# A change to a kernel

A Trainium2 kernel in raw Bass. Each change is traced through the code before it is run; then its result is given, and at the end why.

## The inputs

From the reference program:

~~~python
kernel_name = 'mk_seq_postln_d1_jaxref_r8_12b81b'
~~~

The reference program's inputs, by name, type and shape:

~~~text
L0_attn_x: float32 [16, 512, 128]
L0_attn_W1_q: float32 [64, 256]
L0_attn_W2_q: float32 [64, 256]
L0_attn_W1_k: float32 [64, 128]
L0_attn_W2_k: float32 [64, 128]
L0_attn_Wv: float32 [128, 128]
L0_attn_bv: float32 [128]
L0_attn_Wo: float32 [128, 128]
L0_attn_bo: float32 [128]
L0_ffn_Wg_s: float32 [256, 128]
L0_ffn_Wu_s: float32 [256, 128]
L0_ffn_Wd_s: float32 [128, 256]
L0_ffn_Wg: float32 [8, 256, 128]
L0_ffn_Wu: float32 [8, 256, 128]
L0_ffn_Wd: float32 [8, 128, 256]
L0_ffn_Wr: float32 [8, 128]
L0_ffn_rb: float32 [8]
~~~

## The kernel

This version passes the check below. Parts that the changes do not touch are left out, as marked.

~~~python
import concourse.bass as bass
from concourse import mybir
from contextlib import ExitStack
FP32 = mybir.dt.float32
FP16 = mybir.dt.float16
I32 = mybir.dt.int32
ALU = mybir.AluOpType
ACT = mybir.ActivationFunctionType
AX = mybir.AxisListType
P = 128
T = 512
NT = T // P
H = 16
DH = P // H
HP = H // 4
LINE = 6
FEAT = 32
HH = 2 * H
SPLIT_UP = 1024.0
SCALE = 6.0 ** -0.5
NE = 8
# ... lines 22 to 26 left out
UNIT = 2 * P
CHUNK = 1024
NCHUNK = 5
# ... lines 30 to 48 left out
def block_program(nc, x, W1_q, W2_q, W1_k, W2_k, Wv, bv, Wo, bo, Wg_s, Wu_s, Wd_s, Wg, Wu, Wd, Wr, rb, out):
    NB = x.shape[0]
    ctx = ExitStack()
    with ctx:
# ... lines 53 to 56 left out
        def sem(name):
            return ctx.enter_context(nc.semaphore(name))
# ... lines 59 to 67 left out
        w_allT = sb1("w_allT", [P, 3 * P])
        w_prevT = sb1("w_prevT", [P, P])
# ... lines 70 to 75 left out
        xT = sb1("xT", [P, T + 1])
        p12 = sb1("p12", [P, 2, 2, NT, H, 4])
        v_aug = sb1("v_aug", [P, 2, NT, H, 32])
# ... lines 79 to 85 left out
        qkT = sb1("qkT", [P, 2, HP, 2, T], FP16)
        probs = sb1("probs", [P, 2, NCHUNK, CHUNK])
        oT_raw = sb1("oT_raw", [P, HP, T])
        rden = sb1("rden", [P, NT, H])
# ... lines 90 to 111 left out
        rmax = sb1("rmax", [P, 2, NT])
        rmin = sb1("rmin", [P, NT])
        slot_f = sb1("slot_f", [P, 2, NT])
        slot_i = sb1("slot_i", [P, 2, 2, NT], I32)
        place_i = sb1("place_i", [P, 2, NT], I32)
        NTOK = NB * T
        CAP = NTOK + UNIT
        TAIL = NE * CAP
        x1_dram = nc.dram_tensor("x1_scratch", (NB, T, P), FP32).ap()
        x1T_dram = nc.dram_tensor("x1T_scratch", (NB, P, 2, T), FP16).ap()
        rows_dram = nc.dram_tensor("rows_scratch", (TAIL + UNIT, ROW), FP32).ap()
        z_dram = nc.dram_tensor("z_scratch", (2 * NTOK, P), FP32).ap()
        S = [pb(f"S{i}", [P, CHUNK]) for i in range(2)]
        O = [pb(f"O{i}", [P, T]) for i in range(2)]
        W0 = pb("W0", [P, T])
        W1 = pb("W1", [P, T])
        W = [W0, W1]
# ... lines 129 to 135 stand in the diff
        o_read = sem("o_read")
        outT_full = sem("outT_full"); outT_read = sem("outT_read")
        oT_full = sem("oT_full"); oT_read = sem("oT_read")
        y_full = sem("y_full"); y_read = sem("y_read")
        var_done = sem("var_done"); rstd_done = sem("rstd_done")
        x1_done = sem("x1_done"); x1_out = [sem("x1_out0"), sem("x1_out1")]
        dve_step = sem("dve_step"); pool_step = sem("pool_step")
        xres_done = sem("xres_done"); parted = sem("parted"); pad_done = sem("pad_done"); split_done = sem("split_done")
        x1T_full = sem("x1T_full"); x1T_read = sem("x1T_read"); x1T_out = [sem("x1T_out0"), sem("x1T_out1")]
        logit_full = sem("logit_full"); logit_read = sem("logit_read"); tanh_done = sem("tanh_done")
        picks_done = sem("picks_done"); rank_full = sem("rank_full"); rank_read = sem("rank_read")
        rows_ready = sem("rows_ready"); rows_out = [sem("rows_out0"), sem("rows_out1")]; mate_done = sem("mate_done"); bv_spread = sem("bv_spread")
        loads = [
            (w_nat[0:64, 0, :], W1_q[:, 0:P]), (w_nat[64:128, 0, :], W1_k),
            (w_nat[0:64, 1, :], W2_q[:, 0:P]), (w_nat[64:128, 1, :], W2_k),
            (w_nat[:, 2, :], Wv), (w_nat[0:64, 3, :], W1_q[:, P:2 * P]), (w_nat[64:128, 3, :], W2_q[:, P:2 * P]),
            (w_nat[:, 4, :], Wo),
# ... lines 153 to 166 left out
        def routes(b):
            return not (isinstance(b, int) and b < 2)
        def sends(b):
            return not (isinstance(b, int) and b < 3)
        def ahead(b):
            return not (isinstance(b, int) and b + 2 >= NB)
        def products(dst, many, one):
            d = dst[:, :, :].rearrange("p (s h) l -> p s h l", s=2)
            q_many, k_many = (p12[:, many, s].rearrange("p t h c -> p (t h) c") for s in range(2))
            q_one, k_one = (p12[:, one, s].rearrange("p t h c -> p (t h) c") for s in range(2))
# ... lines 177 to 183 left out
        def _(sp):
# ... lines 185 to 189 left out
            def body(b, par, first, last):
# ... lines 191 to 210 left out
        def _(pool):
# ... lines 212 to 223 left out
            pool.memset(xT[:, 0:1], 0.0).then_inc(consts, 1)
            pool.memset(feat[:, :, :], 0.0).then_inc(consts, 1)
            pool.memset(v_aug[:, :, :, :, :], 0.0).then_inc(pool_step, 1)
            pool.wait_ge(pool_step, 3)
            for par in range(2):
                pool.memset(v_aug[:, par, :, :, DH:DH + 1].rearrange("p t h o -> p (t h) o"), 1.0)\
# ... lines 230 to 236 left out
                               pattern=[[1, P]], channel_multiplier=-1).then_inc(consts, 1)
            for e in range(NE):
                pool.memset(next_slot[:, e:e + 1], float(e * CAP)).then_inc(consts, 1)
            pool.memset(pad_rows[:, :, 0:P + 1], 0.0).then_inc(pad_done, 1)
            pool.memset(pad_rows[:, :, P + 1:P + 2].bitcast(I32), 2 * NTOK).then_inc(pad_done, 1)
            pool.wait_ge(pad_done, 2)
            for par in range(2):
                pool.dma_start(rows_dram[TAIL + par * P:TAIL + (par + 1) * P], pad_rows[:, par, :])\
                    .then_inc(rows_out[par], 16)
            def dispatch(c, par, tiles):
                if tiles[0] == 0:
                    pool.wait_ge(rows_ready, c + 1)
                    pool.sem_inc(parted, 1)
                for t in tiles:
                    for k in range(2):
                        pool.indirect_dma_start(
                            out=rows_dram, in_=xrow[:, par, t, k, :], in_offset=None,
# ... lines 254 to 260 stand in the diff
            def inv_std(c):
                pool.wait_ge(var_done, c + 1)
                pool.tensor_tensor(rstd[:, :], vareps[:, :], minus_half[:, :], ALU.pow).then_inc(rstd_done, 1)
            def mask(b, g, chunks=range(NCHUNK)):
                for c in chunks:
                    pool.wait_ge(s_exp, NCHUNK * HP * b + NCHUNK * g + c + 1)
                    pool.sem_inc(parted, 1)
                    for col, n, step in SQUARES[c]:
                        v = probs[:, g % 2, c, col:col + (n - 1) * step + P] if step == P or n == 1 else None
                        if v is None:
                            v = probs[:, g % 2, c, col:col + n * step].rearrange("p (n k) -> p n k", n=n)[:, :, 0:P]
                        else:
                            v = v.rearrange("p (n k) -> p n k", n=n)
                        pool.affine_select(out=v, in_=v, compare_op=ALU.is_ge, fill=0.0, base=0,
                                           pattern=[[0, n], [1, P]], channel_multiplier=-1).then_inc(masked, 1)
            line_products(0)
# ... lines 277 to 295 stand in the diff
            inv_std(NB - 1)
            dispatch(NB - 2, 0, range(NT))
            dispatch(NB - 1, 1, range(NT))
            for par in range(2):
                pool.wait_ge(rows_out[par], 2 * NT * 16 * NB // 2 + 16)
        NMASK = sum(len(v) for v in SQUARES.values())
        NPROD = 6
        @block.tensor
        def _(pe):
            pe.wait_ge(consts, CONSTS)
            pe.wait_ge(wts_in, 16 * len(loads))
            for j in range(5):
                if j >= 2:
                    pe.wait_ge(wT_read, j - 1)
                pe.transpose(W[j % 2][:, 0:P], w_nat[:, j, :], ident[:, :]).then_inc(wT_full, 1)
            def transpose_x(c, par):
                pe.wait_ge(xin_in[par], 16 * (c // 2 + 1) if isinstance(c, int) else 16 * ((c - par) // 2 + 1))
# ... lines 313 to 330 stand in the diff
                    pe.wait_ge(feat_done, c + 1)
                elif g >= 2 or isinstance(c, int) and c == 0:
                    pe.wait_ge(featT_read, HP * c + g - 1)
                for s in range(2):
                    for t in range(NT):
                        first = s * NT * H + t * H + 4 * g
                        mm = pe.transpose(w[:, s, t * P:(t + 1) * P],
                                          feat[:, first:first + 4, :].rearrange("p h f -> p (h f)"), ident16[:, :])
                mm.then_inc(featT_full, 1)
            MATES = len(BANK_MATE)
            mates = [0]
            def scores(b, par, g, chunks):
                if chunks[0] == 0:
                    mates[0] = 0
                for c in chunks:
                    n = NCHUNK * HP * b + NCHUNK * g + c
                    if not (isinstance(n, int) and n < 2):
                        pe.wait_ge(s_exp, n - 1)
                    if c == 0:
                        pe.wait_ge(featT_read, HP * b + g + 1)
                    for (j, kb), (cc, col) in PIECES.items():
                        if cc == c:
                            q = qkT[32 * j:32 * j + 32, par, g, 0, kb * P:T]
                            k = qkT[32 * j:32 * j + 32, par, g, 1, kb * P:(kb + 1) * P]
                            if (j, kb) in BANK_MATE:
                                mates[0] += 1
                                pe.wait_ge(mate_done, MATES * (HP * b + g) + mates[0])
                            mm = pe.matmul(S[(g + c) % 2][:, col:col + T - kb * P], k, q, start=True, stop=True)
                            if (j, kb) in BANK_MATE.values():
                                mm.then_inc(mate_done, 1)
                    mm.then_inc(s_full, 1)
            def weigh(b, par, g, blocks):
                n = HP * b + g
                if blocks[0] == 0:
                    pe.wait_ge(masked, NMASK * (n + 1))
                    if not (isinstance(n, int) and n < 2):
                        pe.wait_ge(o_read, n - 1)
                for kb in blocks:
                    for j in range(4):
                        c, col = PIECES[(j, kb)]
                        mm = pe.matmul(O[g % 2][32 * j:32 * j + 32, kb * P:T], v_aug[:, par, kb, 4 * g + j, :],
                                       probs[:, g % 2, c, col:col + T - kb * P], start=(kb == 0), stop=(kb == NT - 1),
                                       skip_group_check=True)
                if blocks[-1] == NT - 1:
                    mm.then_inc(pv_done, 1)
# ... lines 376 to 387 stand in the diff
                    mm = pe.transpose(W[(t + 1) % 2][:, g * P:(g + 1) * P], oT_raw[:, g, t * P:(t + 1) * P], ident[:, :])
                mm.then_inc(outT_full, 1)
            def transpose_o(c):
                pe.wait_ge(outT_read, NT * (c + 1))
                for t in range(NT):
                    mm = pe.transpose(W0[:, t * P:(t + 1) * P], o_tok[:, t, :], ident[:, :])
                mm.then_inc(oT_full, 1)
            def project_out(c):
                pe.wait_ge(oT_read, c + 1)
                for t in range(NT):
                    mm = pe.matmul(W0[:, t * P:(t + 1) * P], oT[:, t * P:(t + 1) * P], w_oT[:, :], start=True, stop=True)
                mm.then_inc(y_full, 1)
            pe.wait_ge(wT_read, 5)
            pe.wait_ge(bv_spread, 1)
            pe.matmul(W1[:, 0:P], bv_cols[:, :], w_oT[:, :], start=True, stop=True).then_inc(wT_full, 1)
# ... lines 403 to 411 stand in the diff
            transpose_x(1, 1)
# ... lines 413 to 419 stand in the diff
                for s in range(2):
                    for t in range(NT):
                        mm = pe.transpose(w[:, s, t * P:(t + 1) * P], halves[:, t, s * P:(s + 1) * P], ident16[:, :])
                mm.then_inc(x1T_full, 1)
            def router(c, par):
                pe.wait_ge(x1T_read, c + 1)
                for t in range(NT):
                    for n, (a, w) in enumerate(((0, 0), (0, 1), (1, 0))):
                        mm = pe.matmul(W1[:, t * NE:(t + 1) * NE], x1T[:, par, a, t * P:(t + 1) * P], wr_T[:, w, :],
                                       start=(n == 0), stop=(n == 2))
# ... lines 430 to 437 stand in the diff
                    n = NT - t
                    src = spread(picks[:, t:t + 1, :], 1, n)
                    mm = pe.matmul(W1[:, (t + 1) * NE:(NT + 1) * NE].rearrange("p (n e) -> p n e", n=n), ones16[:, :],
                                   src, start=False, stop=(t == NT - 1), skip_group_check=True)
                mm.then_inc(rank_full, 1)
            def body(b, par, first, last):
                def logits(g, c):
# ... lines 445 to 454 stand in the diff
                logits(0, 3)
# ... lines 456 to 464 stand in the diff
                    transpose_out(b - 1, 1, not last)
                logits(1, 1)
                if not first:
                    transpose_out(b - 1, 2, not last)
                    transpose_out(b - 1, 3, not last)
                logits(1, 2)
                weigh(b, par, 0, (0,))
# ... lines 472 to 479 stand in the diff
                if routes(b):
                    transpose_x1(b - 2, par)
                logits(2, 1)
                if not first:
                    project_out(b - 1)
                logits(2, 2)
                weigh(b, par, 1, (0,))
                logits(2, 3)
                weigh(b, par, 1, (1, 2, 3))
                logits(2, 4)
                if routes(b):
                    router(b - 2, par)
# ... lines 492 to 498 stand in the diff
                logits(3, 1)
                if not last:
                    if not first:
                        pe.wait_ge(y_read, b)
                    transpose_feat(b + 1, 1)
                logits(3, 2)
                weigh(b, par, 2, (0,))
                logits(3, 3)
                weigh(b, par, 2, (1, 2, 3))
                logits(3, 4)
                if not last:
                    transpose_feat(b + 1, 2)
                    transpose_feat(b + 1, 3)
                    if ahead(b):
                        pe.wait_ge(featT_read, HP * (b + 2))
# ... lines 514 to 522 stand in the diff
            project_out(NB - 1)
            ranks(NB - 2)
            transpose_x1(NB - 1, 1)
            router(NB - 1, 1)
# ... lines 527 to 542 stand in the diff
                    act.wait_ge(s_full, NCHUNK * n + c + 1)
                    if c == 0 and not (isinstance(n, int) and n < 2):
                        act.wait_ge(pv_done, n - 1)
                    act.activation(probs[:, g % 2, c, :], S[(g + c) % 2][:, :], ACT.Exp,
                                   scale=-SCALE / SPLIT_UP ** 2).then_inc(s_exp, 1)
            def copy_out(b, g):
                act.wait_ge(pv_done, HP * b + g + 1)
                if g == 0:
                    act.wait_ge(outT_full, NT * b)
                act.copy(oT_raw[:, g, :], O[g % 2][:, :]).then_inc(o_read, 1)
            def copy_oT(c):
                act.wait_ge(oT_full, c + 1)
                act.copy(oT[:, :], W0[:, :]).then_inc(oT_read, 1)
            def copy_x1T(c, par):
                act.wait_ge(x1T_full, c + 1)
                act.wait_ge(x1T_out[par], 16 * ((c - par) // 2) + 16)
                act.copy(x1T[:, par].rearrange("p s n -> p (s n)"), W1[:, :].bitcast(FP16)).then_inc(x1T_read, 1)
            def tanh_logits(c):
                act.wait_ge(logit_read, c + 1)
                act.activation(rt["prob"][:, :, :], rt["logit"][:, :, :], ACT.Tanh, scale=0.5).then_inc(tanh_done, 1)
            def load_x(c, par):
                act.wait_ge(xres_done, c - 1) if not (isinstance(c, int) and c < 2) else None
                act.dma_start(x_in[:, par], x[bass.ds(c, 1)].rearrange("a (t p) d -> p (a t) d", p=P))\
# ... lines 566 to 574 stand in the diff
                exps(b, 0, (0,))
                if not last:
                    copy_points(b + 1, 0)
                exps(b, 0, (1,))
                if not last:
                    copy_points(b + 1, 1)
# ... lines 581 to 594 stand in the diff
                if not first:
                    copy_oT(b - 1)
                exps(b, 2, (0,))
                if routes(b):
                    copy_x1T(b - 2, par)
                exps(b, 2, (1, 2, 3))
                copy_out(b, 1)
                exps(b, 2, (4,))
                exps(b, 3, (0, 1))
                if routes(b):
                    tanh_logits(b - 2)
                exps(b, 3, (2, 3))
                copy_out(b, 2)
                exps(b, 3, (4,))
            over_batches(act, body)
            copy_out(NB - 1, 3)
            copy_x1T(NB - 2, 0)
# ... lines 612 to 616 left out
        def _(dve):
# ... lines 618 to 623 left out
            for j in range(5):
                dve.wait_ge(wT_full, j + 1)
                src = W[j % 2][:, 0:P]
                if j == 2:
                    ins = dve.tensor_copy(w_allT[:, 2 * P:3 * P], src)
                elif j == 4:
                    ins = dve.tensor_copy(w_oT[:, :], src)
                else:
                    src = src.rearrange("p (s h c) -> p s h c", s=2, c=4)
                    dst = (w_allT[:, j * P:(j + 1) * P] if j < 2 else w_prevT[:, :])\
                        .rearrange("p (s h c) -> p s h c", s=2, c=4)
                    for c in range(4):
                        for s in range(2):
                            is_k = j < 2 and s == 1
                            ins = dve.tensor_scalar(dst[:, s, :, 3 - c if is_k else c], src[:, s, :, c],
                                                    -1.0 if c == (3 if is_k else 1) else 1.0, None, ALU.mult)
                ins.then_inc(wT_read, 1)
            dve.wait_ge(wts_in, 16 * len(loads))
            dve.tensor_copy(bv_cols[:, :], spread(bv_col[:, :], 1, P)).then_inc(bv_spread, 1)
            dve.wait_ge(wT_full, 6)
            dve.tensor_tensor(bo_bc[:, :], W1[:, 0:P], bo_bc[:, :], ALU.add).then_inc(wT_read, 1)
            dve.wait_ge(wT_full, 7)
            dve.tensor_scalar(wr_T[:, 0, :], W0[:, 0:NE], UP, None, ALU.mult).then_inc(rank_read, 1)
            dve.wait_ge(rank_read, 1)
            dve.scalar_tensor_tensor(out=wr_T[:, 1, :], in0=W0[:, 0:NE], scalar=UP, in1=wr_T[:, 0, :], op0=ALU.mult,
                                     op1=ALU.subtract).then_inc(wT_read, 1)
            dve.tensor_copy(iota_e[:, :, :], iota_i[:, :, :])
            dve.tensor_copy(rb4[:, :, :], spread(rb_bc[:, :].rearrange("p (o e) -> p o e", o=1), 1, NT))
# ... lines 652 to 661 stand in the diff
            def lines_a2(c):
                dve.wait_ge(prodB_done, NPROD * (c + 1))
                chain(dve.tensor_tensor(prodA[:, :, :], prodA[:, :, :], prodB[:, :, :], ALU.subtract))
                ins = dve.tensor_tensor(prodB[:, :, :], prodA[:, :, :], prodA[:, :, :], ALU.mult)
                chain(ins)
                chain(dve.tensor_reduce(nrm[:, :], prodB[:, :, :], AX.X, ALU.add))
            def lines_b(c):
                chain(dve.tensor_scalar(nrm[:, :], nrm[:, :], 1e-24, None, ALU.max))
                dve.tensor_scalar(nhalf[:, :], nrm[:, :], -0.5, None, ALU.mult)
                chain(dve.tensor_scalar(rs_b[:, :].bitcast(I32), nrm[:, :].bitcast(I32), 1, None,
                                        ALU.logical_shift_right))
                chain(dve.tensor_scalar(rs_a[:, :].bitcast(I32), rs_b[:, :].bitcast(I32), -1.0, float(0x5f3759df),
                                        ALU.mult, ALU.add))
                for _ in range(3):
                    chain(dve.tensor_tensor(rs_b[:, :], rs_a[:, :], rs_a[:, :], ALU.mult))
                    chain(dve.tensor_tensor(rs_b[:, :], rs_b[:, :], nhalf[:, :], ALU.mult))
                    chain(dve.scalar_tensor_tensor(out=rs_a[:, :], in0=rs_b[:, :], scalar=1.5, in1=rs_a[:, :],
                                                   op0=ALU.add, op1=ALU.mult))
            def lines_c(c):
# ... lines 681 to 683 left out
                dve.wait_ge(featT_full, HP * c)
# ... lines 685 to 692 left out
            def copy_feat(c, par, g):
                dve.wait_ge(featT_full, HP * c + g + 1)
                dve.tensor_copy(qkT[:, par, g, :, :].rearrange("p s n -> p (s n)"),
                                W[(g + 1) % 2][:, :].bitcast(FP16)).then_inc(featT_read, 1)
            def normalise(c, t):
                dve.wait_ge(outT_full, NT * c + t + 1)
                w = W[(t + 1) % 2][:, :].rearrange("p (h n) -> p h n", n=32)
                chain(dve.reciprocal(rden[:, t, :].rearrange("p (h o) -> p h o", o=1), w[:, :, DH:DH + 1]))
                dve.tensor_tensor(o_tok[:, t, :].rearrange("p (h d) -> p h d", d=DH), w[:, :, 0:DH],
                                  spread(rden[:, t, :].rearrange("p (h o) -> p h o", o=1), 2, DH), ALU.mult)\
                    .then_inc(outT_read, 1)
            def residual(c, par):
                dve.wait_ge(y_full, c + 1)
                dve.wait_ge(xres_done, c + 1)
                dve.tensor_tensor(ysum[:, :, :], W0[:, :].rearrange("p (t n) -> p t n", t=NT), xres[:, par, :, :],
# ... lines 708 to 732 left out
            def read_logits(c):
                dve.wait_ge(logit_full, c + 1)
                dve.scalar_tensor_tensor(out=rt["logit"][:, :, :], in0=W1[:, 0:NT * NE].rearrange("p (t e) -> p t e", t=NT),
                                         scalar=1.0 / UP ** 2, in1=rb4[:, :, :], op0=ALU.mult, op1=ALU.add)\
                    .then_inc(logit_read, 1)
# ... lines 738 to 757 left out
            def slots(c, par):
                dve.wait_ge(rank_full, c + 1)
                slot = rt["slot"][:, :, :]
                chain(dve.tensor_tensor(slot, W1[:, 0:NT * NE].rearrange("p (t e) -> p t e", t=NT),
                                        spread(next_slot[:, :].rearrange("p (o e) -> p o e", o=1), 1, NT), ALU.add))
                dve.tensor_tensor(next_slot[:, :], next_slot[:, :], W1[:, NT * NE:(NT + 1) * NE], ALU.add)\
                    .then_inc(rank_read, 1)
                for k in range(2):
                    ins = dve.tensor_tensor(oneslot[:, k], one[:, k], slot, ALU.mult)
                chain(ins)
                chain(dve.tensor_reduce(slot_f[:, :, :], oneslot[:, :, :, :], AX.X, ALU.add))
                dve.tensor_copy(slot_i[:, par], slot_f[:, :, :]).then_inc(rows_ready, 1)
            def add_bias(c, par):
                dve.wait_ge(xT_full, c + 1)
                dve.tensor_tensor(xres[:, par, :, :], x_in[:, par, :, :],
                                  spread(bo_bc[:, :].rearrange("p (o n) -> p o n", o=1), 1, NT), ALU.add)\
                    .then_inc(xres_done, 1)
            copy_xT(0)
            lines_a(0)
            lines_a2(0)
            lines_b(0)
            lines_c(0)
            for g in range(HP):
                copy_feat(0, 0, g)
            copy_xT(1)
            add_bias(0, 0)
            def body(b, par, first, last):
# ... lines 785 to 802 stand in the diff
                    read_logits(b - 2)
                if not first:
                    residual(b - 1, 1 - par)
                if not last:
                    for g in range(HP):
                        copy_feat(b + 1, 1 - par, g)
                if ahead(b):
                    copy_xT(b + 2)
                if not last:
                    add_bias(b + 1, 1 - par)
                base[0] = base[0] + count[0]
            per = 4 + (4 + 12 + 2) + 2 + 2 + 13 + 3
            base[0] = count[0]
            body(0, 0, True, False)
            for b in range(1, PEEL):
                body(b, b % 2, False, False)
            start = base[0]
            with dve.Fori(PEEL // 2, NB // 2 - 1) as i:
                base[0] = start + (i - PEEL // 2) * (2 * per)
                body(2 * i, 0, False, False)
                assert count[0] == per, count[0]
                body(2 * i + 1, 1, False, False)
                assert count[0] == per
            base[0] = start + (NB // 2 - 1 - PEEL // 2) * 2 * per
            body(NB - 2, 0, False, False)
# ... lines 828 to 838 stand in the diff
            norm_out(NB - 1, 1)
            split(NB - 1, 1)
            slots(NB - 2, 0)
            read_logits(NB - 1)
            choose(NB - 1, 1)
            slots(NB - 1, 1)
        block_scope.close()
        phase1.close()
        NX = NE + 1
        NSH = NTOK // UNIT
        NRT = 2 * NTOK // UNIT + NE
        NRING = 4
        phase2 = ctx.enter_context(ExitStack())
        def sb2(name, shape, dt=FP32):
            return phase2.enter_context(nc.sbuf_tensor(name, shape, dt))
        w_raw = sb2("w_raw", [P, NX, 6, P])
# ... lines 855 to 884 left out
        w2_in = [sem(f"w2_in{e}") for e in range(NX)]
        w2T_full = sem("w2T_full"); w2T_hi = sem("w2T_hi"); w2T_lo = sem("w2T_lo")
        consts2 = sem("consts2"); slot_end_done = sem("slot_end_done"); table_done = sem("table_done")
        pads_out = sem("pads_out")
        sh_in = [sem(f"sh_in{r}") for r in range(NRING)]
        rt_in = [sem(f"rt_in{r}") for r in range(NRING)]
        xT2_full = sem("xT2_full"); xT2_read = sem("xT2_read")
        gu_full = sem("gu_full"); gate_tanh = sem("gate_tanh"); hid_done = sem("hid_done"); hi_done = sem("hi_done")
        lo_done = sem("lo_done"); down_full = sem("down_full"); acc_done = sem("acc_done")
        y_ready = sem("y_ready"); z_out = [sem(f"z_out{r}") for r in range(NRING)]
        z_in = [sem("z_in0"), sem("z_in1")]; zsum_done = sem("zsum_done"); tot_done = sem("tot_done")
        var2_done = sem("var2_done"); rstd2_done = sem("rstd2_done"); shift_done = sem("shift_done")
        res_done = sem("res_done"); res_out = [sem("res_out0"), sem("res_out1")]
        step2 = sem("step2")
# ... lines 899 to 919 left out
        def _(sp):
# ... lines 921 to 923 left out
            def body(u, n, r, i, shared):
                if shared:
                    if not isinstance(i, int):
                        sp.wait_ge(acc_done, n - NRING + 1)
                    half = r % 2
                    b = (n - half) // 2
                    sp.dma_start(xT_sh[:, r], x1T_dram[bass.ds(b, 1), :, :, half * UNIT:(half + 1) * UNIT]
                                 .rearrange("a p s n -> p (a s) n")).then_inc(sh_in[r], 16)
                    sp.dma_start(x1_in[:, r], x1_dram[bass.ds(b, 1), half * UNIT:(half + 1) * UNIT, :]
                                 .rearrange("o (a p) d -> p (o a) d", p=P)).then_inc(sh_in[r], 16)
                    return
                if isinstance(u, int) and u == NSH:
# ... lines 936 to 942 left out
                if not isinstance(i, int):
# ... lines 944 to 971 left out
        def _(pool):
# ... lines 973 to 988 left out
            def finish(b, par, i):
                pool.wait_ge(z_in[par], 32 * (i + 1))
                if not isinstance(i, int):
# ... lines 992 to 1001 left out
        def _(pe):
            for e in range(NX):
                pe.wait_ge(w2_in[e], 48)
                for h, (a, n) in enumerate(((0, 4), (4, 2))):
                    if e:
                        pe.wait_ge(w2T_lo, 2 * e + h - 1)
                    for k in range(n):
                        mm = pe.transpose(W[h][:, k * P:(k + 1) * P], w_raw[:, e, a + k, :], ident[:, :])
                    mm.then_inc(w2T_full, 1)
            pe.wait_ge(w2T_lo, 2 * NX)
            def gate_up(u, r, xT, e):
                if not (isinstance(u, int) and u < 2):
                    pe.wait_ge(hid_done, u - 1)
                for k in range(4):
                    for n, (a, w) in enumerate(((0, 0), (1, 0), (0, 1))):
                        mm = pe.matmul(S[r % 2][:, k * UNIT:(k + 1) * UNIT], weights(e, w, k), xT[:, a, :],
                                       start=(n == 0), stop=(n == 2))
                mm.then_inc(gu_full, 1)
            def weights(e, w, k):
                if isinstance(e, int):
                    return w_T[:, e, w, k, :]
                return w_T[:, bass.ds(e, 1), w, k, :].rearrange("p o n -> p (o n)")
            def down(u, r, e, shared):
                pe.wait_ge(lo_done, u + 1)
                if isinstance(u, int) and u < NSH + 2:
                    if u >= 2:
                        pe.wait_ge(acc_done, u - 1)
                elif not shared:
# ... lines 1030 to 1033 left out
                for a in range(2):
                    n = 0
                    for k in range(2):
                        for h, w in ((0, 0), (0, 1), (1, 0)):
                            mm = pe.matmul(O[par][:, a * P:(a + 1) * P],
# ... lines 1039 to 1041 left out
                mm.then_inc(down_full, 1)
            def transposes(n, r, i):
                pe.wait_ge(rt_in[r], 16 * (i + 1))
                if not (isinstance(n, int) and n < 2):
                    pe.wait_ge(xT2_read, n - 1)
                w = W[r % 2][:, 0:UNIT].bitcast(FP16).rearrange("p (s m) -> p s m", s=2)
                for s in range(2):
                    for a in range(2):
                        src = rows[:, r, a, s * P // 2:(s + 1) * P // 2].bitcast(FP16)
                        mm = pe.transpose(w[:, s, a * P:(a + 1) * P], src, ident16[:, :])
                mm.then_inc(xT2_full, 1)
            def body(u, n, r, i, shared):
                first = isinstance(n, int) and n == 0
                if shared:
                    pe.wait_ge(sh_in[r], 32 * (i + 1))
                    gate_up(u, r, xT_sh[:, r], 0)
                    if not first:
                        down(u - 1, r - 1, 0, True)
                    return
                if first:
# ... lines 1062 to 1067 left out
                if not first:
                    before = pe.value_load(unit_expert[0:1, bass.ds(n - 1, 1)], min_val=1, max_val=NE)
                    down(u - 1, r - 1, before, False)
                if not (isinstance(n, int) and n == NRT - 1):
# ... lines 1072 to 1087 left out
            last = pe.value_load(unit_expert[0:1, NRT - 1:NRT], min_val=1, max_val=NE)
            down(NSH + NRT - 1, R - 1, last, False)
        @block2.scalar
        def _(act):
            for e in range(NX):
                for h, (a, n) in enumerate(((0, 4), (4, 2))):
                    act.wait_ge(w2T_full, 2 * e + h + 1)
                    act.activation(w_T[:, e, 0, a:a + n, :].rearrange("p k n -> p (k n)"), W[h][:, 0:n * P], ACT.Copy,
# ... lines 1096 to 1103 left out
            def body(u, n, r, i, shared):
                act.wait_ge(gu_full, u + 1)
                if not (isinstance(u, int) and u < 2):
# ... lines 1107 to 1109 left out
                if not shared and not (isinstance(n, int) and n == 0):
                    send(n - 1, (r - 1) % NRING, i if r else i - 1)
                act.wait_ge(hid_done, u + 1)
                if not (isinstance(u, int) and u < 2):
                    act.wait_ge(down_full, u - 1)
                act.copy(hid16[:, r % 2, 0, :], hid[:, r % 2, :]).then_inc(hi_done, 1)
            over_units(act, body)
            send(NRT - 1, NRING - 1, NRT // NRING - 1)
            def finish(b, par, i):
                act.wait_ge(shift_done, b + 1)
                if not isinstance(i, int):
# ... lines 1121 to 1131 left out
        def _(dve):
# ... lines 1133 to 1163 left out
            for e in range(NX):
                for h, (a, n) in enumerate(((0, 4), (4, 2))):
                    dve.wait_ge(w2T_hi, 2 * e + h + 1)
                    dve.scalar_tensor_tensor(out=w_T[:, e, 1, a:a + n, :].rearrange("p k n -> p (k n)"), in0=W[h][:, 0:n * P],
                                             scalar=UP, in1=w_T[:, e, 0, a:a + n, :].rearrange("p k n -> p (k n)"),
                                             op0=ALU.mult, op1=ALU.subtract).then_inc(w2T_lo, 1)
            def copy_xT(n, r):
                dve.wait_ge(xT2_full, n + 1)
                if not (isinstance(n, int) and n < 2):
                    dve.wait_ge(gu_full, NSH + n - 1)
                dve.tensor_copy(xT_rt[:, r % 2].rearrange("p s m -> p (s m)"), W[r % 2][:, 0:UNIT].bitcast(FP16))\
                    .then_inc(xT2_read, 1)
            def add_shared(n, r):
                dve.wait_ge(down_full, n + 1)
                dst = acc[:, bass.ds(2 * n, 2), :] if not isinstance(n, int) else acc[:, 2 * n:2 * n + 2, :]
# ... lines 1179 to 1181 left out
            def body(u, n, r, i, shared):
                par = r % 2
                first = isinstance(n, int) and n == 0
                dve.wait_ge(gate_tanh, u + 1)
                if not (isinstance(u, int) and u < 2):
# ... lines 1187 to 1193 left out
                if shared and not first:
                    add_shared(n - 1, r - 1 if r else NRING - 1)
                if not shared:
                    if first:
                        add_shared(NSH - 1, NRING - 1)
                    if not (isinstance(n, int) and n == NRT - 1):
# ... lines 1200 to 1203 left out
            gated_done = sem("gated_done")
# ... lines 1205 to 1220 left out
            def finish(b, par, i):
                base[0], count[0] = at + PER2 * b, 0
                dve.wait_ge(zsum_done, b + 1)
                if not isinstance(i, int):
                    dve.wait_ge(res_done, b - 1)
                src = acc[:, NT * b:NT * (b + 1), :] if isinstance(b, int) else acc[:, bass.ds(NT * b, NT), :]
# ... lines 1227 to 1263 left out
~~~

## The check

Each version is built for the chip and then run in the instruction-level simulator with its race detector on. The run must end, and the outputs must be finite and agree with the reference within bounds. A version can fail by a data race, a semaphore race, a deadlock, NaN or inf, wrong values, a read of memory that it has not written, or a refusal by the build. The simulator fills memory that was never written with NaN and refuses most reads of bytes that still belong to an earlier tile.

## Change 1, to the kernel above

~~~diff
--- before.py
+++ after.py
@@ -129,7 +129,7 @@
         wts_in = sem("wts_in"); consts = sem("consts"); xin_in = [sem("xin_in0"), sem("xin_in1")]
         wT_full = sem("wT_full"); wT_read = sem("wT_read")
         xT_full = sem("xT_full"); xT_read = sem("xT_read")
-        proj_full = sem("proj_full"); proj_read = sem("proj_read")
+        pts_full = sem("pts_full"); pts_read = sem("pts_read"); val_full = sem("val_full"); val_read = sem("val_read")
         prodB_done = sem("prodB_done"); prodB_read = sem("prodB_read")
         feat_done = sem("feat_done"); featT_full = sem("featT_full"); featT_read = sem("featT_read")
         s_full = sem("s_full"); s_exp = sem("s_exp"); masked = sem("masked"); pv_done = sem("pv_done")
@@ -254,7 +254,7 @@
                             out_offset=bass.IndirectOffsetOnAxis(ap=slot_i[:, par, k, t:t + 1], axis=0),
                             bounds_check=TAIL - 1, oob_is_err=False).then_inc(rows_out[par], 16)
             def line_products(c):
-                pool.wait_ge(proj_read, NT * (c + 1))
+                pool.wait_ge(pts_read, 2 * (c + 1))
                 pool.wait_ge(prodB_read, c)
                 for dst, many, one in products(prodB, 0, 1):
                     pool.tensor_tensor(dst, many, one, ALU.mult).then_inc(prodB_done, 1)
@@ -277,19 +277,20 @@
             def body(b, par, first, last):
                 if routes(b):
                     inv_std(b - 2)
-                mask(b, 0)
-                mask(b, 1, (0,))
+                mask(b, 0, (0, 1))
                 if not last:
                     line_products(b + 1)
-                mask(b, 1, (1, 2, 3, 4))
-                for g, t in ((2, 0), (3, 2)):
-                    mask(b, g, (0,))
+                mask(b, 0, (2, 3, 4))
+                mask(b, 1, (0, 1, 2))
+                for g, t in ((1, 0), (2, 1), (3, 3)):
                     if sends(b):
                         dispatch(b - 3, 1 - par, (t,))
-                    mask(b, g, (1, 2))
-                    if sends(b):
-                        dispatch(b - 3, 1 - par, (t + 1,))
-                    mask(b, g, (3, 4))
+                    mask(b, g, (3, 4) if g == 1 else (0, 1, 2))
+                    if g == 2:
+                        if sends(b):
+                            dispatch(b - 3, 1 - par, (2,))
+                        mask(b, 2, (3, 4))
+                mask(b, 3, (3, 4))
             over_batches(pool, body)
             inv_std(NB - 2)
             dispatch(NB - 3, 1, range(NT))
@@ -313,18 +314,24 @@
                 for t in range(NT):
                     mm = pe.transpose(W0[:, t * P:(t + 1) * P], x_in[:, par, t, :], ident[:, :])
                 mm.then_inc(xT_full, 1)
-            def project(c, t):
-                w = W[(t + 1) % 2]
-                if t == 0:
+            def project_points(c, half):
+                w = W[(half + 1) % 2]
+                if half == 0:
                     pe.wait_ge(xT_read, c + 1)
-                if t >= 2:
-                    pe.wait_ge(proj_read, NT * c + t - 1)
-                pe.matmul(w[:, 0:3 * P], xT[:, 1 + t * P:1 + (t + 1) * P], w_allT[:, :], start=True, stop=False,
-                          skip_group_check=True)
-                pe.matmul(w[:, 0:2 * P].rearrange("p (a n) -> p a n", a=2)[:, :, 0:H * 4], xT[:, t * P:(t + 1) * P],
-                          w_prevT[:, :].rearrange("p (a n) -> p a n", a=2), start=False, stop=True,
-                          skip_group_check=True)\
-                    .then_inc(proj_full, 1)
+                for j in range(2):
+                    t = 2 * half + j
+                    pe.matmul(w[:, 2 * j * P:2 * (j + 1) * P], xT[:, 1 + t * P:1 + (t + 1) * P], w_allT[:, 0:2 * P],
+                              start=True, stop=False, skip_group_check=True)
+                    mm = pe.matmul(w[:, 2 * j * P:2 * (j + 1) * P].rearrange("p (a n) -> p a n", a=2)[:, :, 0:H * 4],
+                                   xT[:, t * P:(t + 1) * P], w_prevT[:, :].rearrange("p (a n) -> p a n", a=2),
+                                   start=False, stop=True, skip_group_check=True)
+                mm.then_inc(pts_full, 1)
+            def project_values(c):
+                pe.wait_ge(pts_read, 2 * (c + 1))
+                for t in range(NT):
+                    mm = pe.matmul(W0[:, t * P:(t + 1) * P], xT[:, 1 + t * P:1 + (t + 1) * P], w_allT[:, 2 * P:3 * P],
+                                   start=True, stop=True)
+                mm.then_inc(val_full, 1)
             def transpose_feat(c, g):
                 w = W[(g + 1) % 2][:, :].bitcast(FP16).rearrange("p (s n) -> p s n", s=2)
                 if g == 0:
@@ -376,12 +383,15 @@
             def transpose_out(c, t, after):
                 if t == 0:
                     pe.wait_ge(o_read, HP * (c + 1))
+                    pe.wait_ge(pts_read, 2 * (c + 3) if after else 2 * NB)
+                    if not (isinstance(c, int) and c < 2):
+                        pe.wait_ge(rank_read, c)
+                elif t == 1:
                     if after:
-                        pe.wait_ge(proj_read, NT * (c + 3))
+                        pe.wait_ge(val_read, c + 3)
                     else:
                         pe.wait_ge(featT_read, HP * NB)
                         pe.wait_ge(y_read, c)
-                        pe.wait_ge(logit_read, c - 1)
                 elif t > 1:
                     pe.wait_ge(outT_read, NT * c + t - 1)
                 for g in range(HP):
@@ -403,9 +413,10 @@
             pe.transpose(W0[:, 0:NE], wr_raw[:, :], ident[0:NE, 0:NE]).then_inc(wT_full, 1)
             pe.wait_ge(wT_read, 7)
             transpose_x(0, 0)
-            for t in range(NT):
-                project(0, t)
-            pe.wait_ge(proj_read, NT)
+            project_points(0, 0)
+            project_points(0, 1)
+            project_values(0)
+            pe.wait_ge(val_read, 1)
             for g in range(HP):
                 transpose_feat(0, g)
             pe.wait_ge(featT_read, HP)
@@ -413,7 +424,7 @@
             def transpose_x1(c, par):
                 pe.wait_ge(split_done, c + 1)
                 pe.wait_ge(rank_read, c + 1)
-                if not sends(c + 2):
+                if not (isinstance(c, int) and c == NB - 1):
                     pe.wait_ge(outT_read, NT * (c + 1) + 3)
                 halves = xrow[:, par, :, 0, 0:P].bitcast(FP16)
                 w = W1[:, :].bitcast(FP16).rearrange("p (s n) -> p s n", s=2)
@@ -430,8 +441,11 @@
                 mm.then_inc(logit_full, 1)
             def ranks(c):
                 pe.wait_ge(picks_done, c + 1)
-                if not (isinstance(c, int) and c > NB - 3):
-                    pe.wait_ge(outT_read, NT * (c + 2) + 3)
+                if not (isinstance(c, int) and c > NB - 5):
+                    pe.wait_ge(pts_read, 2 * (c + 4) + 1)
+                else:
+                    pe.wait_ge(featT_read, HP * NB)
+                    pe.wait_ge(logit_read, c + 1)
                 pe.matmul(W1[:, 0:NT * NE], tri[:, :], picks[:, :, :].rearrange("p t e -> p (t e)"), start=True,
                           stop=False, skip_group_check=True)
                 for t in range(NT):
@@ -445,10 +459,10 @@
                     scores(b, par, g, (c,))
                 logits(0, 0)
                 if not last:
-                    project(b + 1, 0)
+                    project_points(b + 1, 0)
                 logits(0, 1)
                 if not last:
-                    project(b + 1, 1)
+                    project_points(b + 1, 1)
                 logits(0, 2)
                 if not first:
                     weigh(b - 1, 1 - par, 3, (0,))
@@ -456,9 +470,10 @@
                 if not first:
                     weigh(b - 1, 1 - par, 3, (1, 2, 3))
                 logits(0, 4)
-                if not last:
-                    project(b + 1, 2)
-                    project(b + 1, 3)
+                if sends(b):
+                    ranks(b - 3)
+                if not last:
+                    project_values(b + 1)
                 logits(1, 0)
                 if not first:
                     transpose_out(b - 1, 0, not last)
@@ -472,8 +487,6 @@
                 logits(1, 3)
                 weigh(b, par, 0, (1, 2, 3))
                 logits(1, 4)
-                if sends(b):
-                    ranks(b - 3)
                 if not first:
                     transpose_o(b - 1)
                 logits(2, 0)
@@ -492,7 +505,7 @@
                 logits(3, 0)
                 if not last:
                     if first:
-                        pe.wait_ge(proj_read, 2 * NT)
+                        pe.wait_ge(val_read, 2)
                     if routes(b):
                         pe.wait_ge(logit_read, b - 1)
                     transpose_feat(b + 1, 0)
@@ -514,9 +527,9 @@
                         transpose_x(b + 2, par)
             over_batches(pe, body)
             weigh(NB - 1, 1, 3, (0, 1, 2, 3))
+            ranks(NB - 3)
             for t in range(NT):
                 transpose_out(NB - 1, t, False)
-            ranks(NB - 3)
             transpose_x1(NB - 2, 0)
             transpose_o(NB - 1)
             router(NB - 2, 0)
@@ -527,16 +540,17 @@
             ranks(NB - 1)
         @block.scalar
         def _(act):
-            def copy_points(c, t):
-                act.wait_ge(proj_full, NT * c + t + 1)
-                if t == 0:
+            def copy_points(c, half):
+                act.wait_ge(pts_full, 2 * c + half + 1)
+                if half == 0:
                     act.wait_ge(prodB_done, NPROD * c)
                     act.wait_ge(prodB_read, c)
-                act.copy(p12[:, :, :, t].rearrange("p a s h c -> p (a s) (h c)"),
-                         W[(t + 1) % 2][:, 0:2 * P].rearrange("p (a n) -> p a n", a=4))
-            def copy_values(c, par, t):
-                act.copy(v_aug[:, par, t, :, 0:DH], W[(t + 1) % 2][:, 2 * P:3 * P].rearrange("p (h d) -> p h d", d=DH))\
-                    .then_inc(proj_read, 1)
+                act.copy(p12[:, :, :, 2 * half:2 * half + 2].rearrange("p a s t h c -> p (a s) t (h c)"),
+                         W[(half + 1) % 2][:, :].rearrange("p (t a n) -> p a t n", t=2, a=4)).then_inc(pts_read, 1)
+            def copy_values(c, par):
+                act.wait_ge(val_full, c + 1)
+                act.copy(v_aug[:, par, :, :, 0:DH].rearrange("p t h d -> p (t h) d"),
+                         W0[:, :].rearrange("p (n d) -> p n d", d=DH)).then_inc(val_read, 1)
             def exps(b, g, chunks):
                 for c in chunks:
                     n = HP * b + g
@@ -566,9 +580,9 @@
                     .then_inc(xin_in[par], 16)
             load_x(0, 0)
             load_x(1, 1)
-            for t in range(NT):
-                copy_points(0, t)
-                copy_values(0, 0, t)
+            copy_points(0, 0)
+            copy_points(0, 1)
+            copy_values(0, 0)
             def body(b, par, first, last):
                 if ahead(b):
                     load_x(b + 2, par)
@@ -581,14 +595,9 @@
                 exps(b, 0, (2, 3))
                 if not first:
                     copy_out(b - 1, 3)
-                if not last:
-                    copy_values(b + 1, 1 - par, 0)
-                    copy_values(b + 1, 1 - par, 1)
                 exps(b, 0, (4,))
                 if not last:
-                    for t in (2, 3):
-                        copy_points(b + 1, t)
-                        copy_values(b + 1, 1 - par, t)
+                    copy_values(b + 1, 1 - par)
                 exps(b, 1, (0, 1, 2, 3))
                 copy_out(b, 0)
                 exps(b, 1, (4,))
@@ -652,10 +661,10 @@
             dve.wait_ge(wT_read, 7)
             def copy_xT(c):
                 dve.wait_ge(xT_full, c + 1)
-                dve.wait_ge(proj_full, NT * c)
+                dve.wait_ge(val_full, c)
                 dve.tensor_copy(xT[:, 1:T + 1], W0[:, :]).then_inc(xT_read, 1)
             def lines_a(c):
-                dve.wait_ge(proj_read, NT * (c + 1))
+                dve.wait_ge(pts_read, 2 * (c + 1))
                 for dst, many, one in products(prodA, 1, 0):
                     ins = dve.tensor_tensor(dst, many, one, ALU.mult)
                 chain(ins)
@@ -785,18 +794,18 @@
                 count[0] = 0
                 if sends(b):
                     choose(b - 3, 1 - par)
+                if not last:
+                    lines_a(b + 1)
+                    lines_a2(b + 1)
+                if sends(b):
+                    slots(b - 3, 1 - par)
+                if not first:
+                    for t in range(NT):
+                        normalise(b - 1, t)
                 if routes(b):
                     norm_out(b - 2, par)
                     split(b - 2, par)
                 if not last:
-                    lines_a(b + 1)
-                if not first:
-                    for t in range(NT):
-                        normalise(b - 1, t)
-                if sends(b):
-                    slots(b - 3, 1 - par)
-                if not last:
-                    lines_a2(b + 1)
                     lines_b(b + 1)
                     lines_c(b + 1)
                 if routes(b):
@@ -828,11 +837,11 @@
             body(NB - 1, 1, False, True)
             count[0] = 0
             choose(NB - 3, 1)
+            slots(NB - 3, 1)
             norm_out(NB - 2, 0)
             split(NB - 2, 0)
             for t in range(NT):
                 normalise(NB - 1, t)
-            slots(NB - 3, 1)
             residual(NB - 1, 1)
             read_logits(NB - 2)
             choose(NB - 2, 0)
~~~

### Trace

1. The hunks in order.
 - Semaphores: `proj_full`/`proj_read` become `pts_*` and `val_*`.
 - Pool: `line_products` waits `pts_read`; masks and `dispatch` are re-cut.
 - PE: `project` splits into `project_points` (W1, W0) and `project_values` (W0); waits change in `transpose_out`, `transpose_x1` and `ranks`; `ranks(b-3)` moves before `project_values(b+1)`; tail `ranks(NB-3)` moves up.
 - ACT: `copy_points` moves a half into p12, `copy_values` a whole batch into v_aug.
 - DVE: `copy_xT` and `lines_a` waits change; `lines_a2` and `slots` come earlier, `norm_out`/`split` later.

2. Shapes. W0 and W1 are [128,512] fp32, one 2 KiB bank each. `project_points` writes columns 0:256 for j=0 and 256:512 for j=1. The Trainium skill's PSUM page says the first matmul of a group clears bits over the bank, not data. Does j=1's `start=True` spoil j=0? Both j=0 matmuls are already issued, matmuls complete in order, and nothing more accumulates there. Data stays.

3. Copies. The `copy_points` output is `p (a s) t (h c)` = [128,4,2,64]; a stride is 512, s stride 256, so they merge. The input `(t a n)` gives [128,4,2,64], with t stride 256 and a stride 64, matching columns q1,k1,q2,k2. `copy_values` has DH=8: destination (t h)=64 by 8 with stride 32 (t stride 512 = 16·32), source 64 by 8. Both are legal fp32 ACT reads of PSUM, and the index order is right.

4. First trip. `project_points(0,0)` fills W1, `(0,1)` fills W0, and ACT brings `pts_read` to 2. `project_values(0)` waits 2 before rewriting W0. `val_read` 1 then guards `transpose_feat`. DVE's `lines_a(0)` and Pool's products wait `pts_read` 2, both halves of p12.

5. Does `copy_xT` overwrite xT too early? `val_full >= c` means `project_values(c-1)` finished, and the PE point matmuls before it finished too. That holds.

6. W1 in body b: `project_points(b+1,0)` waits `xT_read >= b+2`. `copy_xT(b+1)` follows all `copy_feat(b,·)` on DVE, so W1 and W0 are free. Next, `ranks(b-3)` waits `2 * (c + 4) + 1` = 2b+3, half 0 of batch b+1 copied. At b=3, c=0 the value is 9: batches 0..3 give 8, plus one. Exact.

7. May `transpose_out(b-1,0)` overwrite the ranks in W1 before `slots` reads them? It waits `rank_read >= c` = b-1. One increment comes from `wr_T`, then one per `slots`; after `slots(b-3)` the count is b-1. The increment is on the second W1 read and the first is chained. At b=3, c=2 waits 2, i.e. `slots(0)`. For c<2 no ranks have been issued.

8. W0: `project_values(b+1)` waits `2 * (c + 1)` = 2(b+2), so the half 1 copy is done. `transpose_out(b-1,1)` writes W0 after `val_read >= c+3` = b+2, the copy of values b+1. `transpose_x1(b-2)` waits `outT_read` NT(b-1)+3, the t=2 reading of W1. `transpose_feat(b+1,0)` still waits `logit_read`; the first body's feat g=1 in W0 is covered by `val_read` 2.

9. Is v_aug[1-par] rewritten while `weigh(b-1,·,3)` reads it? ACT calls `copy_out(b-1,3)`, which waits `pv_done` HP·b, before `copy_values(b+1)`. Closed.

10. Last bodies. At b=NB-2, c=NB-5 waits 2(NB-1)+1, reached by half 0 of batch NB-1. At b=NB-1, c=NB-4 takes the else branch: `featT_read` HP·NB and `logit_read` NB-3, both from body NB-2. `transpose_out(NB-2,0)` waits `pts_read` 2NB and `rank_read` NB-2, reached by `slots(NB-4)`; `featT_read` was already awaited by ranks. Its t=1 waits featT and `y_read`, covering W0.

11. Tail. `ranks(NB-3)` waits `picks_done` NB-2 and `logit_read` NB-2, the router of body NB-1. `transpose_out(NB-1,0)` waits `rank_read` NB-1, given by `slots(NB-3)`, which DVE now runs right after `choose(NB-3)`. `transpose_x1(NB-2)` waits NT(NB-1)+3. The exception c=NB-1 avoids an unreachable count, and there `rank_read` NB guards W1. `ranks(NB-2)` and `ranks(NB-1)` wait `logit_read` NB-1 and NB, both reached before `choose`.

12. Is there a cycle? DVE `lines_a2(b+1)` needs Pool products, which follow only `mask(b, 0, (0, 1))` and ACT's two point copies; those need `exps(b,0,(0,1))`. `slots(b-3)` needs `ranks`, whose picks come from `choose` at the head of the DVE body. Pool first waits `rows_ready` after mask 1 chunk 2; `slots` needs no later mask. `normalise` follows `slots`, and PE's t=2 waits only t=0's read. `norm_out(b-2)` needs `inv_std`, first in Pool's body. `transpose_x1` waits for `split`; the PE transposes that it needs are earlier ones. No loop appears.

13. Pool coverage. g0: 0,1 then 2,3,4. g1: 0,1,2 then 3,4. g2: 0,1,2, dispatch tile 2, 3,4. g3: 0,1,2 then 3,4. Tiles go out 0,1,2,3 with one `rows_ready` wait at tile 0. Counts of `masked` and `rows_out` are unchanged.

14. DVE step count: the same chains run in each body, so `per` holds. Could slot_i[1-par] be overwritten under batch b-5's indirect DMA? `slots` has no such wait itself; `split`'s waits are left out, but `split(b-3)` precedes `slots(b-3)` in both orders. `norm_out`/`split` now run between `lines_a2` and `lines_b`, where prodA and nrm are live. Whether they use these as scratch is on left-out lines. Adjacent `choose`/`slots` already occurs at the tail's end, on the same buffers.

15. Forecast: the riskiest new access is `transpose_out(b-1,0)` writing W1 just after `ranks(b-3)`, closed by `pe.wait_ge(rank_read, c)`. Bank handovers and end counts agree; the remaining doubt is unseen scratch use in `norm_out`. A pass is expected.

Verdict before the run: it passes the check (chance of passing: 82 in 100).

### Result

The version passed the check.

## Why change 1 passed

A near version failed with a data race:

~~~text
PsumBankConflict: PSUM bank conflict (core 0): Activation READ(W0) and the earlier PE WRITE(W0) both use PSUM bank 6, partitions 0-31, and nothing orders them: the earlier instruction is PE instruction #274 and engine Activation is only synchronized with PE instructions through #263.
Prior Instruction I-1526 :  PE Matmult out=[dt.float32@W0_set+384:[[512, 128], [1, 128]]] in=[dt.float32@ident_set:[[128, 128], [1, 128]], dt.float32@oT_raw_set+1664:[[2048, 128], [1, 128]]] start_tensor_calc=True stop_tensor_calc=True is_transpose=True tile_size=(128, 128) tile_position=(0, 0)  update:S[outT_full]++1
[cut]
~~~

From that version to this one:

~~~diff
--- before.py
+++ after.py
@@ -384,10 +384,10 @@
                 if t == 0:
                     pe.wait_ge(o_read, HP * (c + 1))
-                    pe.wait_ge(pts_read, 2 * (c + 2) if after else 2 * NB)
+                    pe.wait_ge(pts_read, 2 * (c + 3) if after else 2 * NB)
                     if not (isinstance(c, int) and c < 2):
                         pe.wait_ge(rank_read, c)
                 elif t == 1:
                     if after:
-                        pe.wait_ge(val_read, c + 2)
+                        pe.wait_ge(val_read, c + 3)
                     else:
                         pe.wait_ge(featT_read, HP * NB)
~~~

The tightest place is the hand-over of W0. `project_values(b + 1)` fills W0, and ACT reads it in `copy_values(b + 1, 1 - par)`. After scores chunk (1,0) PE writes the same bank again in `transpose_out(b - 1, 1, not last)`, because `W[(t + 1) % 2]` is W0 for t=1. With c=b-1, `pe.wait_ge(val_read, c + 3)` asks for b+2 increments, that is batches 0 to b+1, so the read has finished.

The near version waited `c + 2` = b+1, which batches 0 to b already meet. Its message names a PE transpose at `W0_set+384` from `oT_raw_set+1664`, updating `outT_full`. 1664 = 3·512 + 128, so g=3, t=1: exactly this write. The Activation READ(W0) is likely `copy_values`; the message cuts that instruction off. The other line that differs, `pts_read`, is not what guards W0: `project_values(b+1)` already waits `2 * (c + 1)` = 2(b+2) earlier on PE.

The rule comes from the message and the Trainium skill's PSUM page: two engines on one bank and quadrant must be ordered. A semaphore count that an earlier batch already meets does not order a write after a later batch's read. Here the write could also replace values before ACT copied them. The W1 hand-over rests on `pe.wait_ge(rank_read, c)`; a version without it is not run.

On a chip. No chip run of this version is shown, and a pass in the simulator leaves that open.

The trace in hindsight. Step 8 decided it: `val_read >= c+3` = b+2 covers the copy of values b+1. The recounts in steps 6, 7, 10 and 11 hold.

Step 12 is false in "which follow only `mask(b, 0, (0, 1))`": for `routes(b)`, `inv_std(b - 2)` comes first on Pool and waits `var_done` at b-1. Its increment is on left-out lines; had it been in `norm_out(b-2)`, now after `lines_a2(b+1)`, the body would deadlock. The pass settles that it arrives earlier.

Step 12 on `split` and step 14 on slot_i and scratch use also rested on left-out lines. The pass shows no fault there in the simulator. Step 15 ranked the W1 write as riskiest; the near version broke at W0, which step 8 had closed.

To carry over. When a projection is split and its PSUM bank is handed from one reader to the next writer by batch-numbered counts, work out which batch each wait's number names, and check that an earlier batch does not already meet it. When work on one engine is moved, list every wait ahead of it on the partner engine's queue.
